# Embedding lookup, three-layer compressed interaction network and top MLP

A Trainium2 kernel in raw Bass, and a series of changes to it. Each change is traced through the code, then its result is given.

The gpsimd engine gathers embedding rows for 16 groups of 32 samples into `raw`; the sync engine stores them to `x_dram` and reloads them into `rota`, from which it makes rotated copies in `rota` and `rotb`. Per group, the vector engine forms pairwise products in `z`, and the tensor engine contracts them into `l0acc` and then multiplies the result, split into high and low parts, by `w1` through the four PSUM banks of `yq`, over 64 slots of 4 tiles by 16 quads. The vector and scalar engines scale each quad by `xs` out of `yq`; the scalar engine's first quad of a tile goes straight into `acc_p`, and its other results pass through three `tmp` slots to be added by gpsimd, or by the vector engine for the `MIXED` quad. One further bank, `gx`, carries the transposes, the layer-2 products and the sums in a fixed order under `gx_ready` and `gx_taken`. Counting semaphores with thresholds computed from group, tile and quad order everything, and the top layers follow after the last group.

## The inputs

The reference program's inputs, by name, type and shape:

~~~text
dense_ctx: float32 [512, 16]
ids: int32 [512, 64]
tbl_0: float32 [12500, 16]
tbl_1: float32 [1000, 16]
tbl_2: float32 [1000, 16]
tbl_3: float32 [125000, 16]
tbl_4: float32 [12500, 16]
tbl_5: float32 [1250, 16]
tbl_6: float32 [12500, 16]
tbl_7: float32 [125000, 16]
tbl_8: float32 [1000, 16]
tbl_9: float32 [1250, 16]
tbl_10: float32 [125000, 16]
tbl_11: float32 [12500, 16]
tbl_12: float32 [1250, 16]
tbl_13: float32 [125000, 16]
tbl_14: float32 [1250, 16]
tbl_15: float32 [1000, 16]
tbl_16: float32 [1250, 16]
tbl_17: float32 [1250, 16]
tbl_18: float32 [12500, 16]
tbl_19: float32 [1000, 16]
tbl_20: float32 [12500, 16]
tbl_21: float32 [12500, 16]
tbl_22: float32 [12500, 16]
tbl_23: float32 [125000, 16]
tbl_24: float32 [1250, 16]
tbl_25: float32 [12500, 16]
tbl_26: float32 [125000, 16]
tbl_27: float32 [1000, 16]
tbl_28: float32 [1250, 16]
tbl_29: float32 [1000, 16]
tbl_30: float32 [125000, 16]
tbl_31: float32 [1250, 16]
tbl_32: float32 [125000, 16]
tbl_33: float32 [12500, 16]
tbl_34: float32 [125000, 16]
tbl_35: float32 [1000, 16]
tbl_36: float32 [1250, 16]
tbl_37: float32 [1000, 16]
tbl_38: float32 [12500, 16]
tbl_39: float32 [12500, 16]
tbl_40: float32 [1250, 16]
tbl_41: float32 [125000, 16]
tbl_42: float32 [125000, 16]
tbl_43: float32 [12500, 16]
tbl_44: float32 [1250, 16]
tbl_45: float32 [1000, 16]
tbl_46: float32 [12500, 16]
tbl_47: float32 [125000, 16]
tbl_48: float32 [12500, 16]
tbl_49: float32 [1000, 16]
tbl_50: float32 [125000, 16]
tbl_51: float32 [12500, 16]
tbl_52: float32 [12500, 16]
tbl_53: float32 [1000, 16]
tbl_54: float32 [12500, 16]
tbl_55: float32 [1250, 16]
tbl_56: float32 [1000, 16]
tbl_57: float32 [1000, 16]
tbl_58: float32 [1000, 16]
tbl_59: float32 [1250, 16]
tbl_60: float32 [12500, 16]
tbl_61: float32 [1250, 16]
tbl_62: float32 [1250, 16]
tbl_63: float32 [1000, 16]
W_top1: float32 [400, 512]
b_top1: float32 [512]
W_top2: float32 [512, 256]
b_top2: float32 [256]
W_top3: float32 [256, 1]
L0_rec_W0: float32 [4096, 128]
L0_rec_W1: float32 [8192, 128]
L0_rec_W2: float32 [8192, 128]
~~~

## The kernel

This version passes the check below.

~~~python
from contextlib import ExitStack
import numpy as np
import concourse.bass as bass
from concourse import mybir
ALU = mybir.AluOpType
ACT = mybir.ActivationFunctionType
AX = mybir.AxisListType
F32 = mybir.dt.float32
F32R = mybir.dt.float32r
I32 = mybir.dt.int32
P = 128
B = 512
F = 64
D = 16
N = 128
COLS = 512
SAMPLES = COLS // D
GROUPS = B // SAMPLES
TILES = COLS // P
TS = P // D
BLOCK = 4
BLOCKS = GROUPS // BLOCK
H1, H2 = 512, 256
QUAD = 4
QUADS = F // QUAD
SLOTS = TILES * QUADS
YBANKS = 4
ROTA = 5
ROTB = 4
TILES0 = [(kb, a) for kb in range(ROTB) for a in range(ROTA if kb == 0 else ROTA - 1)]
NT0 = len(TILES0)
ZBUFS = 3
ZHBUFS = 2
SPLIT = range(1, NT0, 2)
NSPLIT = len(SPLIT)
MIXED = [8]
DVE_QUADS = [q for q in range(QUADS) if q % 2 == 0]
ACT_QUADS = [q for q in range(QUADS) if q % 2 == 1 or q in MIXED]
POOL_QUADS = [q for q in range(QUADS) if q % 2 == 1][1:]
ND, NA, ADDS = len(DVE_QUADS), len(ACT_QUADS), len(POOL_QUADS)
TMPS = 3
FOLD_AFTER = {DVE_QUADS[1]: 0, DVE_QUADS[3]: 1, DVE_QUADS[4]: 2}
HIGH_SLOT = 5
LOW_SLOT = 10
XS3_SLOT = 4
XT_SLOT = 8
X_OUT_SLOT = 9
L0_SLOT = [18 + (n * 40) // (NT0 - 1) for n in range(NT0)]
Z_SLOT = [s - 8 for s in L0_SLOT]
ZHI_SLOT = [s - 6 for s in L0_SLOT]
ZLO_SLOT = [s - 4 for s in L0_SLOT]
COPY_SLOT = {2: 0, 3: 1, 4: 2}
HIGH0_SLOT = 59
LOW0_SLOT = 60
SUM_SLOT = 12
G_SLOT = 12
G_OUT_SLOT = 13
H_SLOT = 18
H_OUT_SLOT = 19
GX_USES = 2 + TILES
LEAD = 1
GX_END = GROUPS * GX_USES + BLOCKS - 2 + LEAD
def quads_before(quads, slot):
    return slot // QUADS * len(quads) + sum(q < slot % QUADS for q in quads)
AHEAD_D = LEAD - quads_before(DVE_QUADS, 1 - YBANKS)
AHEAD_A = LEAD - quads_before(ACT_QUADS, 1 - YBANKS)
def halves_done(k, quads):
    return k * (2 * TILES * ND) + 2 * (quads + AHEAD_D)
def act_done(k, quads):
    return k * (TILES * NA) + (quads + AHEAD_A)
def adds_done(k, adds):
    return k * (TILES * ADDS) + (adds + LEAD)
def folds_done(k, folds):
    return k * (3 * TILES) + (folds + LEAD)
def gx_count(k, block, uses):
    return k * GX_USES + block + (uses + LEAD)
def tmp_slot(t, a):
    return (t * (NA - 1) + a - 1) % TMPS
def in_loops(eng, group, phase):
    with eng.Fori(0, BLOCKS - 1, 1) as block:
        with eng.Fori(0, BLOCK, 1) as q:
            group(eng.snap(block * BLOCK + q), q, block, True)
        phase(block)
    last = BLOCKS - 1
    with eng.Fori(0, BLOCK - 1, 1) as q:
        group(eng.snap(q + last * BLOCK), q, last, True)
    group(GROUPS - 1, BLOCK - 1, last, False)
def dlrm(nc, tables, ids, id_base, mask, eye, w0a, w0b, w1, w2, dense, wt1, bt1, wt2, bt2, wt3, y):
    x_dram = nc.dram_tensor("x_scratch", (GROUPS, F, COLS), F32, kind="Internal").ap()
    with ExitStack() as ctx:
        def sb(name, shape, dt=F32):
            return ctx.enter_context(nc.sbuf_tensor(name, shape, dt))
        def psum(name, shape):
            return ctx.enter_context(nc.psum_tensor(name, shape, F32))
        def sem(name):
            return ctx.enter_context(nc.semaphore(name))
        h0sum = sb("h0sum", [P, B])
        h1sum = sb("h1sum", [P, SAMPLES + B])
        h2sum = sb("h2sum", [P, TS + B])
        ident = sb("ident", [P, P])
        rota = sb("rota", [P, ROTA, COLS])
        rotb = sb("rotb", [P, ROTB, COLS])
        w1_hi = sb("w1_hi", [P, F * N], F32R)
        w1_lo = sb("w1_lo", [P, F * N], F32R)
        w2_sb = sb("w2_sb", [P, F, N])
        w0 = sb("w0", [P, NT0 - NSPLIT, N])
        w0_hi = sb("w0_hi", [P, NSPLIT, N], F32R)
        w0_lo = sb("w0_lo", [P, NSPLIT, N], F32R)
        gbuf = sb("gbuf", [P, F, P + TS])
        base_sb = sb("base_sb", [P, D], I32)
        idx = sb("idx", [P, (GROUPS + 1) * D], I32)
        idx_now = sb("idx_now", [P, D], I32)
        raw = sb("raw", [P, D * D])
        xnext = sb("xnext", [P, TILES, F])
        xs = sb("xs", [P, TILES, F])
        mask_sb = sb("mask_sb", [P, TS])
        bd = sb("bd", [P, TS, F])
        z = sb("z", [P, ZBUFS, COLS])
        z_hi = sb("z_hi", [P, ZHBUFS, COLS], F32R)
        z_lo = sb("z_lo", [P, ZHBUFS, COLS], F32R)
        h0_hi = sb("h0_hi", [P, COLS], F32R)
        h0_lo = sb("h0_lo", [P, COLS], F32R)
        tmp = sb("tmp", [P, TMPS, QUAD * N])
        acc_d = sb("acc_d", [P, 2, QUAD * N])
        acc_p = sb("acc_p", [P, 2, QUAD * N])
        h1 = sb("h1", [P, TILES, N])
        yq = psum("yq", [P, YBANKS, QUAD * N])
        l0acc = psum("l0acc", [P, COLS])
        gx = psum("gx", [P, COLS])
        ids_in = sem("ids_in")
        idx_ready = sem("idx_ready")
        consts_in = sem("consts_in")
        w0_in = sem("w0_in")
        w0_summed = sem("w0_summed")
        w0_hi_ready = sem("w0_hi_ready")
        w0_ready = sem("w0_ready")
        w1_in = [sem("w1_in0"), sem("w1_in1")]
        w1_hi_ready = sem("w1_hi_ready")
        w1_lo_ready = sem("w1_lo_ready")
        w2_in = sem("w2_in")
        looked_up = sem("looked_up")
        idx_staged = sem("idx_staged")
        x_written = sem("x_written")
        xt_in = sem("xt_in")
        rotb_in = [sem(f"rotb_in{kb}") for kb in range(ROTB)]
        rota_in = [None] + [sem(f"rota_in{a}") for a in range(1, ROTA)]
        z_ready = sem("z_ready")
        z_used = sem("z_used")
        z_hi_ready = sem("z_hi_ready")
        z_lo_ready = sem("z_lo_ready")
        h0_hi_ready = sem("h0_hi_ready")
        h0_lo_ready = sem("h0_lo_ready")
        h0_summed = sem("h0_summed")
        xs_ready = sem("xs_ready")
        bd_ready = sem("bd_ready")
        y_ready = sem("y_ready")
        dve_half = sem("dve_half")
        act_quad = sem("act_quad")
        pool_add = sem("pool_add")
        fold = sem("fold")
        gx_ready = sem("gx_ready")
        gx_taken = sem("gx_taken")
        zeroed = sem("zeroed")
        first_x_out = sem("first_x_out")
        bd_zeroed = sem("bd_zeroed")
        weights_in = sem("weights_in")
        dense_turned = sem("dense_turned")
        dense_ready = sem("dense_ready")
        lin1 = sem("lin1")
        hid1_ready = sem("hid1_ready")
        lin2 = sem("lin2")
        hid2_ready = sem("hid2_ready")
        lin3 = sem("lin3")
        y_in_sbuf = sem("y_in_sbuf")
        y_out = sem("y_out")
        a_flat, b_flat = rota[:].rearrange("p a c -> p (a c)"), rotb[:].rearrange("p a c -> p (a c)")
        small = H1 + B + B // P * D
        wt1_sb = a_flat[:, 0:3 * H1].rearrange("p (k f) -> p k f", f=H1)
        wt2_sb = a_flat[:, 3 * H1:3 * H1 + H1 // P * H2].rearrange("p (k f) -> p k f", f=H2)
        wt1d_sb = b_flat[0:D, 0:H1]
        dense_t = b_flat[0:D, H1:H1 + B]
        dense_sb = b_flat[:, H1 + B:small].rearrange("p (b d) -> p b d", d=D)
        bt1_sb = b_flat[:, small:small + H1 // P]
        bt2_sb = b_flat[:, small + H1 // P:small + (H1 + H2) // P]
        wt3_sb = b_flat[:, small + (H1 + H2) // P:small + (H1 + 2 * H2) // P]
        hid1 = [acc_d[:, 0, :], acc_d[:, 1, :], acc_p[:, 0, :], acc_p[:, 1, :]]
        hid2 = [z[:, 0, :], z[:, 1, :]]
        y_sb = z[0:1, 2, :]
        lin2_bank = [gx, l0acc]
        w1_view = w1.rearrange("(i j) n -> j i n", j=P)
        w2_view = w2.rearrange("(i j) n -> j i n", j=P)
        start = gbuf[:].rearrange("p i b -> p (i b)")
        w0a_sb = start[:, 0:NT0 * N].rearrange("p (t n) -> p t n", n=N)
        w0b_sb = start[:, NT0 * N:2 * NT0 * N].rearrange("p (t n) -> p t n", n=N)
        ids_sb = start[:, 2 * NT0 * N:2 * NT0 * N + GROUPS * D].bitcast(I32)
        CH = F // 4
        stage = [w2_sb[:, 0:CH, :], w2_sb[:, CH:2 * CH, :]]
        block = ctx.enter_context(nc.Block())
        @block.sync
        def _(sp):
            for r in range(TILES):
                rows = slice(r * SAMPLES, (r + 1) * SAMPLES)
                sp.dma_start(ids_sb[rows, :].rearrange("s (g f) -> s g f", f=D),
                             ids[:, r * D:(r + 1) * D].rearrange("(g s) f -> s g f", s=SAMPLES)).then_inc(ids_in, 16)
            sp.dma_start(base_sb[:], id_base).then_inc(ids_in, 16)
            sp.dma_start(ident[:], eye).then_inc(consts_in, 16)
            sp.dma_start(mask_sb[:], mask).then_inc(consts_in, 16)
            sp.dma_start(w0a_sb, w0a).then_inc(w0_in, 16)
            sp.dma_start(w0b_sb, w0b).then_inc(w0_in, 16)
            for c in range(2):
                sp.dma_start(stage[c], w1_view[:, c * CH:(c + 1) * CH, :]).then_inc(w1_in[c], 16)
            def bring(g, z_done):
                sp.wait_ge(looked_up, g * (16 * D) + 16 * D)
                dst = x_dram[bass.ds(g, 1), :, :].rearrange("o (r f) (s d) -> (o r) s f d", f=D, d=D)
                for r in range(TILES):
                    sp.dma_start(dst[r], raw[r * SAMPLES:(r + 1) * SAMPLES, :].rearrange("s (f d) -> s f d", d=D)).then_inc(x_written, 16)
                sp.wait_ge(x_written, g * (16 * TILES) + 16 * TILES)
                if z_done is not None:
                    sp.wait_ge(z_ready, z_done)
                for h in range(2):
                    sp.dma_start(rota[h * F:(h + 1) * F, 0, :], x_dram[bass.ds(g, 1), :, :].rearrange("o f c -> (o f) c")).then_inc(xt_in, 16)
                sp.wait_ge(xt_in, g * 32 + 32)
                for kb in range(ROTB):
                    for h in range(2):
                        first = F - 2 * kb - (1 - h)
                        sp.dma_start(rotb[h * F:(h + 1) * F, kb, :], rota[first:first + F, 0, :]).then_inc(rotb_in[kb], 16)
                    for a in range(1, ROTA) if kb == 0 else ():
                        for h in range(2):
                            sp.dma_start(rota[h * F:(h + 1) * F, a, :], rota[8 * a:8 * a + F, 0, :]).then_inc(rota_in[a], 16)
            bring(0, None)
            bring(1, NT0 + LEAD)
            sp.wait_ge(w1_lo_ready, F // CH)
            sp.dma_start(w2_sb[:], w2_view).then_inc(w2_in, 16)
            with sp.Fori(1, GROUPS - 1, 1) as k:
                bring(k + 1, k * NT0 + (NT0 + LEAD))
            sp.wait_ge(z_ready, GROUPS * NT0 + LEAD)
            sp.dma_start(dense_sb, dense.rearrange("(b p) d -> p b d", p=P)).then_inc(weights_in, 16)
            sp.dma_start(wt1_sb, wt1[0:3 * P, :].rearrange("(k p) f -> p k f", p=P)).then_inc(weights_in, 16)
            sp.dma_start(wt1d_sb, wt1[3 * P:3 * P + D, :]).then_inc(weights_in, 16)
            sp.dma_start(wt2_sb, wt2.rearrange("(k p) f -> p k f", p=P)).then_inc(weights_in, 16)
            with nc.allow_non_contiguous_dma(reason="a few hundred words"):
                sp.dma_start(bt1_sb, bt1.rearrange("(k p) -> p k", p=P)).then_inc(weights_in, 16)
                sp.dma_start(bt2_sb, bt2.rearrange("(k p) -> p k", p=P)).then_inc(weights_in, 16)
                sp.dma_start(wt3_sb, wt3.rearrange("(k p) o -> p (k o)", p=P)).then_inc(weights_in, 16)
            sp.wait_ge(y_in_sbuf, 1)
            sp.dma_start(y.rearrange("b o -> o b"), y_sb).then_inc(y_out, 16)
            sp.wait_ge(y_out, 16)
        def lookups(first, last):
            for f in range(first, last):
                nc.gpsimd.indirect_dma_start(out=raw[:, f * D:(f + 1) * D], out_offset=None, in_=tables,
                                             in_offset=bass.IndirectOffsetOnAxis(ap=idx_now[:, f:f + 1], axis=0)).then_inc(looked_up, 16)
        @block.gpsimd
        def _(pool):
            def stage_idx(g):
                nc.gpsimd.tensor_copy(idx_now[:], idx[:, bass.ds(g * D, D)]).then_inc(idx_staged, 1)
                pool.wait_ge(idx_staged, g + 1)
            for s in (pool_add, bd_ready):
                nc.gpsimd.sem_inc(s, LEAD)
            nc.gpsimd.memset(idx[:, GROUPS * D:], 0)
            pool.wait_ge(ids_in, 16 * (TILES + 1))
            nc.gpsimd.tensor_tensor(idx[:, 0:GROUPS * D].rearrange("p (g f) -> p g f", f=D), ids_sb.rearrange("p (g f) -> p g f", f=D),
                                    base_sb[:].unsqueeze(1).to_broadcast([P, GROUPS, D]), ALU.add).then_inc(idx_ready, 1)
            pool.wait_ge(idx_ready, 1)
            stage_idx(0)
            lookups(0, D)
            nc.gpsimd.memset(bd[:], 0.0).then_inc(bd_zeroed, 1)
            pool.wait_ge(x_written, 16 * TILES)
            stage_idx(1)
            lookups(0, D)
            pool.wait_ge(bd_zeroed, 1)
            pool.wait_ge(zeroed, 3)
            pool.wait_ge(consts_in, 32)
            def group(k, q, block_, layer0):
                given = 0
                for t in range(TILES):
                    if layer0 and t == 0:
                        pool.wait_ge(x_written, k * (16 * TILES) + 2 * 16 * TILES)
                        stage_idx(k + 2)
                    for a, quad in enumerate(POOL_QUADS, 1):
                        scaled = ACT_QUADS.index(quad)
                        pool.wait_ge(act_quad, act_done(k, t * NA + scaled + 1))
                        if a > 1:
                            pool.wait_ge(pool_add, adds_done(k, t * ADDS + a - 1))
                        acc = acc_p[:, t % 2, :]
                        nc.gpsimd.tensor_tensor(acc, acc, tmp[:, tmp_slot(t, scaled), :], ALU.add).then_inc(pool_add, 1)
                        if a == ADDS:
                            pool.wait_ge(xs_ready, k * TILES + (t + 1 + LEAD))
                            pool.wait_ge(gx_ready, gx_count(k, block_, ([2, 4, 5, 6] if layer0 else [1, 3, 4, 5])[t]))
                            nc.gpsimd.tensor_tensor(bd[:], xs[:, t:t + 1, :].to_broadcast([P, TS, F]),
                                                    mask_sb[:].unsqueeze(2).to_broadcast([P, TS, F]), ALU.mult).then_inc(bd_ready, 1)
                        upto = min(D, -(-(t * ADDS + a) * D // ((TILES - 1) * ADDS)))
                        if layer0 and upto > given:
                            lookups(given, upto)
                            given = upto
            in_loops(pool, group, lambda block_: None)
            pool.wait_ge(looked_up, (GROUPS + 1) * 16 * D)
        @block.scalar
        def _(act):
            def copy(out, in_, done):
                nc.scalar.activation(out, in_, ACT.Copy).then_inc(done, 1)
            def high(g, part):
                cols = slice(0, 3 * P) if part == 0 else slice(3 * P, COLS)
                copy(h0_hi[:, cols], l0acc[:, cols], h0_hi_ready)
            def z_high(g, n):
                act.wait_ge(z_ready, g * NT0 + (n + 1 + LEAD))
                if not (isinstance(g, int) and g == 0 and n // 2 < ZHBUFS):
                    act.wait_ge(z_used, g * NT0 + max(0, n - 2 * ZHBUFS + 1))
                copy(z_hi[:, n // 2 % ZHBUFS, :], z[:, n % ZBUFS, :], z_hi_ready)
            def x_out(g, uses):
                act.wait_ge(gx_ready, uses)
                act.wait_ge(xs_ready, g * TILES + LEAD)
                copy(xnext[:], gx[:].rearrange("p (t h i) -> p t h i", h=2, i=F)[:, :, 0, :], gx_taken)
            for s in (gx_taken, h0_hi_ready, z_hi_ready):
                nc.scalar.sem_inc(s, LEAD)
            nc.scalar.sem_inc(act_quad, AHEAD_A)
            act.wait_ge(w0_summed, 4)
            copy(w0_hi[:], w0a_sb[:, 1:NT0:2, :], w0_hi_ready)
            for c in range(2):
                act.wait_ge(w1_in[c], 16)
                copy(w1_hi[:, c * CH * N:(c + 1) * CH * N], stage[c].rearrange("p i n -> p (i n)"), w1_hi_ready)
            for c in range(2, F // CH):
                act.wait_ge(w1_lo_ready, c - 1)
                act.dma_start(stage[c % 2], w1_view[:, c * CH:(c + 1) * CH, :]).then_inc(w1_in[c % 2], 16)
            for c in range(2, F // CH):
                act.wait_ge(w1_in[c % 2], 32)
                copy(w1_hi[:, c * CH * N:(c + 1) * CH * N], stage[c % 2].rearrange("p i n -> p (i n)"), w1_hi_ready)
            act.wait_ge(gx_ready, 1)
            copy(xnext[:], gx[:].rearrange("p (t h i) -> p t h i", h=2, i=F)[:, :, 0, :], first_x_out)
            for n in SPLIT:
                z_high(0, n)
            act.wait_ge(z_used, NT0)
            high(0, 0)
            def group(k, q, block_, layer0):
                uses = 0
                for s in range(SLOTS):
                    t, qd = s // QUADS, s % QUADS
                    if qd in ACT_QUADS:
                        a = ACT_QUADS.index(qd)
                        if a == 0:
                            act.wait_ge(xs_ready, k * TILES + (t + 1 + LEAD))
                            act.wait_ge(fold, folds_done(k, max(0, 3 * (t - 1) + 1)))
                            out = acc_p[:, t % 2, :]
                        else:
                            before = t * (NA - 1) + a - 1 - TMPS
                            if before < 0:
                                act.wait_ge(pool_add, adds_done(k, 0))
                                act.wait_ge(dve_half, halves_done(k, LEAD - AHEAD_D))
                            else:
                                tile, quad = before // (NA - 1), ACT_QUADS[before % (NA - 1) + 1]
                                if quad in MIXED:
                                    act.wait_ge(dve_half, halves_done(k, tile * ND + DVE_QUADS.index(quad) + 1))
                                else:
                                    act.wait_ge(pool_add, adds_done(k, tile * ADDS + POOL_QUADS.index(quad) + 1))
                            out = tmp[:, tmp_slot(t, a), :]
                        act.wait_ge(y_ready, k * SLOTS + (s + 1))
                        for m in range(QUAD):
                            i = qd * QUAD + m
                            ins = nc.scalar.activation(out[:, m * N:(m + 1) * N], yq[:, s % YBANKS, m * N:(m + 1) * N],
                                                       ACT.Copy, scale=xs[:, t, i:i + 1])
                        ins.then_inc(act_quad, 1)
                    if s == HIGH_SLOT:
                        act.wait_ge(h0_lo_ready, k * 2 + (1 + LEAD))
                        high(k, 1)
                    if layer0 and s == X_OUT_SLOT:
                        x_out(k + 1, gx_count(k, block_, 1))
                        uses += 1
                    if qd == G_OUT_SLOT:
                        uses += 1
                        act.wait_ge(gx_ready, gx_count(k, block_, uses))
                        copy(gbuf[:, :, bass.ds(q * (TILES * TS) + t * TS, TS)].rearrange("p i s -> p s i"),
                             gx[:].rearrange("p (s i) -> p s i", i=F), gx_taken)
                    if s == H_OUT_SLOT:
                        uses += 1
                        act.wait_ge(gx_ready, gx_count(k, block_, uses))
                        copy(h1sum[:, bass.ds(k * SAMPLES, SAMPLES)], gx[:, 0:SAMPLES], gx_taken)
                    for n in SPLIT if layer0 else ():
                        if s == ZHI_SLOT[n]:
                            z_high(k + 1, n)
                    if layer0 and s == HIGH0_SLOT:
                        act.wait_ge(z_used, k * NT0 + 2 * NT0)
                        act.wait_ge(y_ready, k * SLOTS + 3 * QUADS)
                        high(k + 1, 0)
            def phase(block_):
                act.wait_ge(gx_ready, gx_count(block_ * BLOCK + BLOCK, block_, 1))
                copy(h2sum[:, bass.ds(block_ * P, P)], gx[:, 0:P], gx_taken)
            in_loops(act, group, phase)
            act.wait_ge(dense_turned, 1)
            copy(dense_t, l0acc[0:D, :], dense_ready)
            act.wait_ge(gx_ready, GX_END + 1)
            copy(gbuf[:, :, P:].rearrange("p i s -> p s i"), gx[:].rearrange("p (s i) -> p s i", i=F), gx_taken)
            act.wait_ge(gx_ready, GX_END + 2)
            copy(h1sum[:, B:B + SAMPLES], gx[:, 0:SAMPLES], gx_taken)
            act.wait_ge(gx_ready, GX_END + 3)
            copy(h2sum[:, B - P:], gx[:, 0:P + TS], gx_taken)
            act.wait_ge(weights_in, 16 * 7)
            for m in range(H1 // P):
                act.wait_ge(lin1, m + 1)
                nc.scalar.activation(hid1[m], yq[:, m, :], ACT.Relu, bias=bt1_sb[:, m:m + 1]).then_inc(hid1_ready, 1)
            for m in range(H2 // P):
                act.wait_ge(lin2, m + 1)
                nc.scalar.activation(hid2[m], lin2_bank[m][:], ACT.Relu, bias=bt2_sb[:, m:m + 1]).then_inc(hid2_ready, 1)
        @block.vector
        def _(dve):
            def product(g, n):
                kb, a = TILES0[n]
                if a == 0:
                    dve.wait_ge(rotb_in[kb], g * 32 + 32)
                elif kb == 0:
                    dve.wait_ge(rota_in[a], g * 32 + 32)
                if not (isinstance(g, int) and g == 0 and n < ZBUFS):
                    dve.wait_ge(z_used, g * NT0 + max(0, n - ZBUFS + 1))
                nc.vector.tensor_tensor(z[:, n % ZBUFS, :], rotb[:, kb, :], rota[:, a, :], ALU.mult).then_inc(z_ready, 1)
            def z_low(g, n):
                dve.wait_ge(z_hi_ready, g * NSPLIT + (n // 2 + 1 + LEAD))
                half = n // 2 % ZHBUFS
                nc.vector.tensor_tensor(z_lo[:, half, :], z[:, n % ZBUFS, :], z_hi[:, half, :].bitcast(F32), ALU.subtract).then_inc(z_lo_ready, 1)
            def low(g, part):
                cols = slice(0, 3 * P) if part == 0 else slice(3 * P, COLS)
                dve.wait_ge(h0_hi_ready, g * 2 + (part + 1 + LEAD))
                nc.vector.tensor_tensor(h0_lo[:, cols], l0acc[:, cols], h0_hi[:, cols].bitcast(F32),
                                        ALU.subtract).then_inc(h0_lo_ready, 1)
            def sum_depths(g):
                nc.vector.tensor_reduce(h0sum[:, bass.ds(g * SAMPLES, SAMPLES)], l0acc[:].rearrange("p (s d) -> p s d", d=D),
                                        AX.X, ALU.add).then_inc(h0_summed, 1)
            def scalars(t):
                nc.vector.tensor_copy(xs[:, t, :], xnext[:, t, :]).then_inc(xs_ready, 1)
            for s in (h0_lo_ready, h0_summed, xs_ready, fold, z_ready, z_lo_ready):
                nc.vector.sem_inc(s, LEAD)
            nc.vector.memset(h1[:], 0.0).then_inc(zeroed, 1)
            nc.vector.memset(acc_d[:], 0.0).then_inc(zeroed, 1)
            nc.vector.memset(acc_p[:], 0.0).then_inc(zeroed, 1)
            dve.wait_ge(zeroed, 3)
            nc.vector.sem_inc(dve_half, 2 * AHEAD_D)
            dve.wait_ge(w0_in, 32)
            nc.vector.tensor_tensor(w0a_sb[0:F, 0, :], w0a_sb[0:F, 0, :], w0b_sb[0:F, 0, :], ALU.add).then_inc(w0_summed, 1)
            nc.vector.tensor_tensor(w0a_sb[F:P, NT0 - 1, :], w0a_sb[F:P, NT0 - 1, :], w0b_sb[F:P, NT0 - 1, :], ALU.add).then_inc(w0_summed, 1)
            nc.vector.tensor_tensor(w0a_sb[:, 1:ROTA - 1, :], w0a_sb[:, 1:ROTA - 1, :], w0b_sb[:, 1:ROTA - 1, :], ALU.add).then_inc(w0_summed, 1)
            nc.vector.tensor_tensor(w0a_sb[:, ROTA:NT0 - 1, :], w0a_sb[:, ROTA:NT0 - 1, :], w0b_sb[:, ROTA:NT0 - 1, :],
                                    ALU.add).then_inc(w0_summed, 1)
            dve.wait_ge(w0_summed, 4)
            nc.vector.tensor_copy(w0[:], w0a_sb[:, 0:NT0:2, :]).then_inc(w0_ready, 1)
            dve.wait_ge(w0_hi_ready, 1)
            nc.vector.tensor_tensor(w0_lo[:], w0a_sb[:, 1:NT0:2, :], w0_hi[:].bitcast(F32), ALU.subtract).then_inc(w0_ready, 1)
            def w1_low(c):
                cols = slice(c * CH * N, (c + 1) * CH * N)
                dve.wait_ge(w1_hi_ready, c + 1)
                nc.vector.tensor_tensor(w1_lo[:, cols], stage[c % 2].rearrange("p i n -> p (i n)"), w1_hi[:, cols].bitcast(F32),
                                        ALU.subtract).then_inc(w1_lo_ready, 1)
            for c in range(F // CH):
                w1_low(c)
            for n in range(NT0):
                product(0, n)
                if n - 1 in SPLIT:
                    z_low(0, n - 1)
            dve.wait_ge(first_x_out, 1)
            for t in range(TILES - 1):
                scalars(t)
            low(0, 0)
            def fold_step(k, t, step):
                par, acc, slot = (t + 1) % 2, acc_d[:, (t + 1) % 2, :], (t - 1) % TILES
                if step == 0:
                    dve.wait_ge(pool_add, adds_done(k, t * ADDS))
                    dve.wait_ge(dve_half, halves_done(k, t * ND))
                    nc.vector.tensor_tensor(acc, acc, acc_p[:, par, :], ALU.add).then_inc(fold, 1)
                elif step == 1:
                    dve.wait_ge(fold, folds_done(k, 3 * t + 1))
                    nc.vector.tensor_tensor(acc[:, 0:2 * N], acc[:, 0:2 * N], acc[:, 2 * N:4 * N], ALU.add).then_inc(fold, 1)
                else:
                    dve.wait_ge(fold, folds_done(k, 3 * t + 2))
                    nc.vector.tensor_tensor(h1[:, slot, :], acc[:, 0:N], acc[:, N:2 * N], ALU.add).then_inc(fold, 1)
            def group(k, q_, block_, layer0):
                for s in range(SLOTS):
                    t, q = s // QUADS, s % QUADS
                    if q - 1 in MIXED:
                        j = DVE_QUADS.index(q - 1)
                        dve.wait_ge(act_quad, act_done(k, t * NA + ACT_QUADS.index(q - 1) + 1))
                        dve.wait_ge(dve_half, halves_done(k, t * ND + j))
                        acc = acc_d[:, t % 2, :]
                        nc.vector.tensor_tensor(acc, acc, tmp[:, tmp_slot(t, ACT_QUADS.index(q - 1)), :], ALU.add).then_inc(dve_half, 2)
                    if q in DVE_QUADS and q not in MIXED:
                        j = DVE_QUADS.index(q)
                        dve.wait_ge(y_ready, k * SLOTS + (s + 1))
                        if j == 0:
                            dve.wait_ge(xs_ready, k * TILES + (t + 1 + LEAD))
                            dve.wait_ge(fold, folds_done(k, 3 * t))
                        for m in range(QUAD):
                            i = q * QUAD + m
                            part, out = yq[:, s % YBANKS, m * N:(m + 1) * N], acc_d[:, t % 2, m * N:(m + 1) * N]
                            if j == 0:
                                ins = nc.vector.tensor_scalar(out, part, xs[:, t, i:i + 1], None, ALU.mult)
                            else:
                                if m % 2 == 0:
                                    dve.wait_ge(dve_half, halves_done(k, t * ND + j - 1) + (m // 2 + 1))
                                ins = nc.vector.scalar_tensor_tensor(out=out, in0=part, scalar=xs[:, t, i:i + 1], in1=out,
                                                                     op0=ALU.mult, op1=ALU.add)
                            if m % 2 == 1:
                                ins.then_inc(dve_half, 1)
                    if s == XS3_SLOT:
                        dve.wait_ge(act_quad, act_done(k, 0))
                        dve.wait_ge(dve_half, halves_done(k, 0))
                        dve.wait_ge(bd_ready, k * TILES + LEAD)
                        scalars(TILES - 1)
                    if s == LOW_SLOT:
                        low(k, 1)
                    if s == SUM_SLOT:
                        sum_depths(k)
                    if q in FOLD_AFTER:
                        if FOLD_AFTER[q] == 2:
                            dve.wait_ge(gx_ready, gx_count(k, block_, 0) if t == 0 else gx_count(k, block_, (3 if layer0 else 2) + t - 1))
                        fold_step(k, t, FOLD_AFTER[q])
                    if layer0:
                        for n in range(NT0):
                            if s == Z_SLOT[n]:
                                product(k + 1, n)
                            if s == ZLO_SLOT[n] and n in SPLIT:
                                z_low(k + 1, n)
                        if t == TILES - 1 and q in COPY_SLOT:
                            c = COPY_SLOT[q]
                            dve.wait_ge(act_quad, act_done(k, (c + 1) * NA))
                            dve.wait_ge(dve_half, halves_done(k, (c + 1) * ND))
                            dve.wait_ge(bd_ready, k * TILES + (c + 1 + LEAD))
                            dve.wait_ge(gx_taken, gx_count(k, block_, 1))
                            scalars(c)
                        if s == LOW0_SLOT:
                            low(k + 1, 0)
            in_loops(dve, group, lambda block_: None)
            dve.wait_ge(gx_ready, GX_END)
            for step in range(3):
                fold_step(GROUPS, 0, step)
            dve.wait_ge(lin3, 1)
            nc.vector.tensor_copy(y_sb, yq[0:1, 0, :]).then_inc(y_in_sbuf, 1)
        @block.tensor
        def _(pe):
            def turn(g, taken):
                pe.wait_ge(xt_in, g * 32 + 32)
                if taken is not None:
                    pe.wait_ge(gx_taken, taken)
                for t in range(TILES):
                    ins = nc.tensor.transpose(gx[:, t * P:(t + 1) * P], rota[:, 0, t * P:(t + 1) * P], ident[:])
                ins.then_inc(gx_ready, 1)
            def contract0(g, n):
                if n == 0 and not (isinstance(g, int) and g == 0):
                    pe.wait_ge(h0_lo_ready, g * 2 + LEAD)
                    pe.wait_ge(h0_summed, g + LEAD)
                if n in SPLIT:
                    pe.wait_ge(z_lo_ready, g * NSPLIT + (n // 2 + 1 + LEAD))
                    hi = z_hi[:, n // 2 % ZHBUFS, :]
                    nc.tensor.matmul(l0acc[:], w0_hi[:, n // 2, :], hi, start=False, stop=False)
                    nc.tensor.matmul(l0acc[:], w0_lo[:, n // 2, :], hi, start=False, stop=False)
                    nc.tensor.matmul(l0acc[:], w0_hi[:, n // 2, :], z_lo[:, n // 2 % ZHBUFS, :], start=False, stop=False).then_inc(z_used, 1)
                else:
                    pe.wait_ge(z_ready, g * NT0 + (n + 1 + LEAD))
                    nc.tensor.matmul(l0acc[:], w0[:, n // 2, :], z[:, n % ZBUFS, :],
                                     start=(n == 0), stop=(n == NT0 - 1)).then_inc(z_used, 1)
            def g_product(t):
                nc.tensor.matmul(gx[:], h1[:, (t - 1) % TILES, :], bd[:].rearrange("p s i -> p (s i)"),
                                 start=True, stop=True).then_inc(gx_ready, 1)
            def sum_h1():
                for t in range(TILES):
                    ins = nc.tensor.matmul(gx[:, t * TS:(t + 1) * TS], h1[:, t, :], mask_sb[:], start=True, stop=True)
                ins.then_inc(gx_ready, 1)
            pe.wait_ge(consts_in, 32)
            turn(0, None)
            pe.wait_ge(w0_ready, 2)
            for n in range(NT0):
                contract0(0, n)
            pe.wait_ge(w1_lo_ready, F // CH)
            pe.wait_ge(zeroed, 3)
            pe.wait_ge(first_x_out, 1)
            pe.wait_ge(bd_zeroed, 1)
            def group(k, q_, block_, layer0):
                uses = 0
                for s in range(SLOTS):
                    t, q = s // QUADS, s % QUADS
                    if q == 0:
                        pe.wait_ge(h0_lo_ready, k * 2 + (LEAD + (1 if t < TILES - 1 else 2)))
                    before = s - YBANKS
                    if before % QUADS in DVE_QUADS and before % QUADS not in MIXED:
                        pe.wait_ge(dve_half, halves_done(k, quads_before(DVE_QUADS, before + 1)))
                    else:
                        pe.wait_ge(act_quad, act_done(k, quads_before(ACT_QUADS, before + 1)))
                    lhs = slice(t * P, (t + 1) * P)
                    rhs = slice(q * QUAD * N, (q + 1) * QUAD * N)
                    bank = yq[:, s % YBANKS, :]
                    nc.tensor.matmul(bank, h0_hi[:, lhs], w1_hi[:, rhs], start=True, stop=False)
                    nc.tensor.matmul(bank, h0_hi[:, lhs], w1_lo[:, rhs], start=False, stop=False)
                    nc.tensor.matmul(bank, h0_lo[:, lhs], w1_hi[:, rhs], start=False, stop=True).then_inc(y_ready, 1)
                    if layer0:
                        if s == XT_SLOT:
                            turn(k + 1, gx_count(k, block_, uses))
                            uses += 1
                        for n in range(NT0):
                            if s == L0_SLOT[n]:
                                contract0(k + 1, n)
                    if q == G_SLOT:
                        pe.wait_ge(gx_taken, gx_count(k, block_, uses))
                        pe.wait_ge(fold, folds_done(k, 3 * t + 3))
                        pe.wait_ge(bd_ready, k * TILES + (t + LEAD))
                        g_product(t)
                        uses += 1
                    if s == H_SLOT:
                        pe.wait_ge(gx_taken, gx_count(k, block_, uses))
                        sum_h1()
                        uses += 1
            def phase(block_):
                pe.wait_ge(w2_in, 16)
                pe.wait_ge(gx_taken, gx_count(block_ * BLOCK + BLOCK, block_, 0))
                layer2(P)
            def layer2(samples):
                for i in range(F):
                    ins = nc.tensor.matmul(gx[:, 0:samples], w2_sb[:, i, :], gbuf[:, i, 0:samples], start=(i == 0), stop=(i == F - 1))
                ins.then_inc(gx_ready, 1)
            in_loops(pe, group, phase)
            def lin1_term(ms, weight, features, last=False):
                for m in ms:
                    ins = nc.tensor.matmul(yq[:, m, :], weight[:, m * P:(m + 1) * P], features, start=weight is first_weight, stop=last)
                    if last:
                        ins.then_inc(lin1, 1)
            first_weight = wt1_sb[:, 0, :]
            all_m = range(H1 // P)
            pe.wait_ge(weights_in, 16 * 7)
            pe.wait_ge(h0_lo_ready, GROUPS * 2 + LEAD)
            pe.wait_ge(h0_summed, GROUPS + LEAD)
            for c in range(B // P):
                ins = nc.tensor.transpose(l0acc[0:D, c * P:(c + 1) * P], dense_sb[:, c, :], ident[:])
            ins.then_inc(dense_turned, 1)
            pe.wait_ge(dve_half, halves_done(GROUPS, 0))
            pe.wait_ge(act_quad, act_done(GROUPS, 0))
            lin1_term(all_m, first_weight, h0sum[:])
            pe.wait_ge(gx_taken, GX_END)
            pe.wait_ge(fold, folds_done(GROUPS, 3))
            pe.wait_ge(bd_ready, GROUPS * TILES + LEAD)
            g_product(0)
            pe.wait_ge(dense_ready, 1)
            lin1_term(all_m[:2], wt1d_sb, dense_t)
            pe.wait_ge(gx_taken, GX_END + 1)
            sum_h1()
            lin1_term(all_m[2:], wt1d_sb, dense_t)
            pe.wait_ge(gx_taken, GX_END + 2)
            layer2(P + TS)
            lin1_term(all_m, wt1_sb[:, 1, :], h1sum[:, SAMPLES:])
            pe.wait_ge(gx_taken, GX_END + 3)
            lin1_term(all_m, wt1_sb[:, 2, :], h2sum[:, TS:], last=True)
            for m in range(H2 // P):
                for n in all_m:
                    pe.wait_ge(hid1_ready, n + 1)
                    ins = nc.tensor.matmul(lin2_bank[m][:], wt2_sb[:, n, m * P:(m + 1) * P], hid1[n], start=(n == 0), stop=(n == all_m[-1]))
                ins.then_inc(lin2, 1)
            for m in range(H2 // P):
                pe.wait_ge(hid2_ready, m + 1)
                ins = nc.tensor.matmul(yq[0:1, 0, :], wt3_sb[:, m:m + 1], hid2[m], start=(m == 0), stop=(m == H2 // P - 1))
            ins.then_inc(lin3, 1)
def kernel(**inputs):
    import concourse.bacc as _bacc
    from concourse.bass_utils import run_bass_kernel_spmd as _run
    a = {name: np.ascontiguousarray(x) for name, x in inputs.items()}
    tables = np.concatenate([a[f"tbl_{f}"] for f in range(F)], axis=0)
    starts = np.cumsum([0] + [a[f"tbl_{f}"].shape[0] for f in range(F - 1)]).astype(np.int32)
    id_base = np.repeat(starts.reshape(TILES, D), SAMPLES, axis=0)
    part = np.arange(P)
    shift = np.stack([2 * kb + (part < F) for kb in range(ROTB)], 1)
    first = np.stack([(part + 8 * r) % F for _, r in TILES0], 1)
    second = np.stack([(part - shift[:, kb]) % F for kb, _ in TILES0], 1)
    w0 = a["L0_rec_W0"]
    mask = (part[:, None] // D == np.arange(TS)).astype(np.float32)
    arrays = {
        "tables": tables, "ids": a["ids"], "id_base": id_base, "mask": mask, "eye": np.eye(P, dtype=np.float32),
        "w0a": w0[first * F + second], "w0b": w0[second * F + first], "w1": a["L0_rec_W1"], "w2": a["L0_rec_W2"],
        "dense": a["dense_ctx"], "wt1": a["W_top1"], "bt1": a["b_top1"], "wt2": a["W_top2"], "bt2": a["b_top2"], "wt3": a["W_top3"],
    }
    nc = _bacc.Bacc("TRN2", target_bir_lowering=False, num_devices=1)
    args = [nc.dram_tensor(f"{n}_dram", x.shape, mybir.dt.from_np(x.dtype), kind="ExternalInput").ap() for n, x in arrays.items()]
    args.append(nc.dram_tensor("y_dram", (B, 1), F32, kind="ExternalOutput").ap())
    dlrm(nc, *args)
    r = _run(nc, [{f"{n}_dram": x for n, x in arrays.items()}], core_ids=[0])
    return r.results[0]["y_dram"]
~~~

## The check

Each version is built for the chip and then run in the instruction-level simulator with its race detector on. The run must end, and the outputs must be finite and agree with the reference within bounds. A version can fail by a data race (a PSUM bank conflict among them), a semaphore race, a deadlock, NaN or inf, wrong values, a read of memory that it has not written, or a refusal by the build. The simulator fills memory that was never written with NaN and refuses most reads of bytes that still belong to an earlier tile.

## Change 1, to the kernel above

~~~diff
--- before.py
+++ after.py
@@ -44,7 +44,7 @@
 LOW_SLOT = 10
 XS3_SLOT = 4
 XT_SLOT = 8
-X_OUT_SLOT = 9
+X_OUT_SLOT = 8
 L0_SLOT = [18 + (n * 40) // (NT0 - 1) for n in range(NT0)]
 Z_SLOT = [s - 8 for s in L0_SLOT]
 ZHI_SLOT = [s - 6 for s in L0_SLOT]
@@ -59,6 +59,8 @@
 H_OUT_SLOT = 19
 GX_USES = 2 + TILES
 LEAD = 1
+XPARTS = 2
+X_WRITTEN = 16 * TILES * XPARTS
 GX_END = GROUPS * GX_USES + BLOCKS - 2 + LEAD
 def quads_before(quads, slot):
     return slot // QUADS * len(quads) + sum(q < slot % QUADS for q in quads)
@@ -210,11 +212,14 @@
             for c in range(2):
                 sp.dma_start(stage[c], w1_view[:, c * CH:(c + 1) * CH, :]).then_inc(w1_in[c], 16)
             def bring(g, z_done):
-                sp.wait_ge(looked_up, g * (16 * D) + 16 * D)
                 dst = x_dram[bass.ds(g, 1), :, :].rearrange("o (r f) (s d) -> (o r) s f d", f=D, d=D)
-                for r in range(TILES):
-                    sp.dma_start(dst[r], raw[r * SAMPLES:(r + 1) * SAMPLES, :].rearrange("s (f d) -> s f d", d=D)).then_inc(x_written, 16)
-                sp.wait_ge(x_written, g * (16 * TILES) + 16 * TILES)
+                src = raw[:].rearrange("s (f d) -> s f d", d=D)
+                for part in range(XPARTS):
+                    fields = slice(part * D // XPARTS, (part + 1) * D // XPARTS)
+                    sp.wait_ge(looked_up, g * (16 * D) + 16 * fields.stop)
+                    for r in range(TILES):
+                        sp.dma_start(dst[r][:, fields, :], src[r * SAMPLES:(r + 1) * SAMPLES, fields, :]).then_inc(x_written, 16)
+                sp.wait_ge(x_written, g * X_WRITTEN + X_WRITTEN)
                 if z_done is not None:
                     sp.wait_ge(z_ready, z_done)
                 for h in range(2):
@@ -264,7 +269,7 @@
             stage_idx(0)
             lookups(0, D)
             nc.gpsimd.memset(bd[:], 0.0).then_inc(bd_zeroed, 1)
-            pool.wait_ge(x_written, 16 * TILES)
+            pool.wait_ge(x_written, X_WRITTEN)
             stage_idx(1)
             lookups(0, D)
             pool.wait_ge(bd_zeroed, 1)
@@ -274,7 +279,7 @@
                 given = 0
                 for t in range(TILES):
                     if layer0 and t == 0:
-                        pool.wait_ge(x_written, k * (16 * TILES) + 2 * 16 * TILES)
+                        pool.wait_ge(x_written, k * X_WRITTEN + 2 * X_WRITTEN)
                         stage_idx(k + 2)
                     for a, quad in enumerate(POOL_QUADS, 1):
                         scaled = ACT_QUADS.index(quad)
@@ -303,8 +308,7 @@
                 copy(h0_hi[:, cols], l0acc[:, cols], h0_hi_ready)
             def z_high(g, n):
                 act.wait_ge(z_ready, g * NT0 + (n + 1 + LEAD))
-                if not (isinstance(g, int) and g == 0 and n // 2 < ZHBUFS):
-                    act.wait_ge(z_used, g * NT0 + max(0, n - 2 * ZHBUFS + 1))
+                act.wait_ge(z_used, g * NT0 + max(0, n - 2 * ZHBUFS + 1))
                 copy(z_hi[:, n // 2 % ZHBUFS, :], z[:, n % ZBUFS, :], z_hi_ready)
             def x_out(g, uses):
                 act.wait_ge(gx_ready, uses)
@@ -326,8 +330,6 @@
                 copy(w1_hi[:, c * CH * N:(c + 1) * CH * N], stage[c % 2].rearrange("p i n -> p (i n)"), w1_hi_ready)
             act.wait_ge(gx_ready, 1)
             copy(xnext[:], gx[:].rearrange("p (t h i) -> p t h i", h=2, i=F)[:, :, 0, :], first_x_out)
-            for n in SPLIT:
-                z_high(0, n)
             act.wait_ge(z_used, NT0)
             high(0, 0)
             def group(k, q, block_, layer0):
@@ -411,7 +413,7 @@
                     dve.wait_ge(z_used, g * NT0 + max(0, n - ZBUFS + 1))
                 nc.vector.tensor_tensor(z[:, n % ZBUFS, :], rotb[:, kb, :], rota[:, a, :], ALU.mult).then_inc(z_ready, 1)
             def z_low(g, n):
-                dve.wait_ge(z_hi_ready, g * NSPLIT + (n // 2 + 1 + LEAD))
+                dve.wait_ge(z_hi_ready, (g - 1) * NSPLIT + (n // 2 + 1 + LEAD))
                 half = n // 2 % ZHBUFS
                 nc.vector.tensor_tensor(z_lo[:, half, :], z[:, n % ZBUFS, :], z_hi[:, half, :].bitcast(F32), ALU.subtract).then_inc(z_lo_ready, 1)
             def low(g, part):
@@ -450,8 +452,6 @@
                 w1_low(c)
             for n in range(NT0):
                 product(0, n)
-                if n - 1 in SPLIT:
-                    z_low(0, n - 1)
             dve.wait_ge(first_x_out, 1)
             for t in range(TILES - 1):
                 scalars(t)
@@ -542,8 +542,11 @@
                 if n == 0 and not (isinstance(g, int) and g == 0):
                     pe.wait_ge(h0_lo_ready, g * 2 + LEAD)
                     pe.wait_ge(h0_summed, g + LEAD)
-                if n in SPLIT:
-                    pe.wait_ge(z_lo_ready, g * NSPLIT + (n // 2 + 1 + LEAD))
+                if isinstance(g, int) and g == 0:
+                    pe.wait_ge(z_ready, n + 1 + LEAD)
+                    nc.tensor.matmul(l0acc[:], w0a_sb[:, n, :], z[:, n % ZBUFS, :], start=(n == 0), stop=(n == NT0 - 1)).then_inc(z_used, 1)
+                elif n in SPLIT:
+                    pe.wait_ge(z_lo_ready, (g - 1) * NSPLIT + (n // 2 + 1 + LEAD))
                     hi = z_hi[:, n // 2 % ZHBUFS, :]
                     nc.tensor.matmul(l0acc[:], w0_hi[:, n // 2, :], hi, start=False, stop=False)
                     nc.tensor.matmul(l0acc[:], w0_lo[:, n // 2, :], hi, start=False, stop=False)
@@ -561,9 +564,10 @@
                 ins.then_inc(gx_ready, 1)
             pe.wait_ge(consts_in, 32)
             turn(0, None)
-            pe.wait_ge(w0_ready, 2)
+            pe.wait_ge(w0_summed, 4)
             for n in range(NT0):
                 contract0(0, n)
+            pe.wait_ge(w0_ready, 2)
             pe.wait_ge(w1_lo_ready, F // CH)
             pe.wait_ge(zeroed, 3)
             pe.wait_ge(first_x_out, 1)
~~~

The change writes `raw` to `x_dram` in two field halves, runs the first group's `contract0` directly on `w0a_sb` and `z`, and moves `X_OUT_SLOT` to 8. Two things are to be checked: whether each `looked_up` threshold guarantees that the gathers of the fields being written have landed in `raw`, and whether `w0a_sb` is summed before, and stays intact in `gbuf` through, those matmuls.

`lookups(0, D)` issues sixteen indirect DMAs with no wait between them; lookup `f` fills `raw[:, f * D:(f + 1) * D]` and adds 16 to `looked_up`. For `g` = 0 the sync engine waits for 16 * 8 = 128 before storing fields 0 to 7, and for 256 before fields 8 to 15. The Trainium skill's page on DMA bandwidth and descriptors states that the 16 arrives as single increments from engines that finish independently, so DMAs in flight on one semaphore mix their counts. 256 needs every lookup. 128 is also reached by eight increments from each of the sixteen lookups.

Four additions raise `w0_summed` to 4, which the tensor engine awaits before `contract0(0, n)`. `w0a_sb` lies in `gbuf`, next written by the scalar engine's `G_OUT_SLOT` copy, behind a `gx_ready` from a `g_product` issued after these seventeen matmuls. This place holds.

The wait for 128 is a semaphore race: the first store can send words of `raw` that have not landed.

Verdict: it fails with a semaphore race.

Result: the version failed with a semaphore race.

~~~text
SemaphoreRace: SP (I-64) waits for semaphore $112 looked_up >= 128, which can be met by Pool (I-239) (incremented it to 16), Pool (I-242) (incremented it to 32), Pool (I-245) (incremented it to 48), Pool (I-248) (incremented it to 64), Pool (I-251) (incremented it to 80), Pool (I-254) (incremented it to 96), Pool (I-257) (incremented it to 112), Pool (I-260) (incremented it to 128) and also by Pool (I-263) (incremented it to 144), Pool (I-266) (incremented it to 160), Pool (I-269) (incremented it to 176), Pool (I-272) (incremented it to 192), Pool (I-275) (incremented it to 208), Pool (I-278) (incremented it to 224), Pool (I-281) (incremented it to 240), Pool (I-284) (incremented it to 256): on hardware the wait may pass after either.
~~~

## Change 2, to the kernel above

~~~diff
--- before.py
+++ after.py
@@ -611,44 +611,81 @@
                     ins = nc.tensor.matmul(gx[:, 0:samples], w2_sb[:, i, :], gbuf[:, i, 0:samples], start=(i == 0), stop=(i == F - 1))
                 ins.then_inc(gx_ready, 1)
             in_loops(pe, group, phase)
-            def lin1_term(ms, weight, features, last=False):
-                for m in ms:
-                    ins = nc.tensor.matmul(yq[:, m, :], weight[:, m * P:(m + 1) * P], features, start=weight is first_weight, stop=last)
-                    if last:
-                        ins.then_inc(lin1, 1)
-            first_weight = wt1_sb[:, 0, :]
-            all_m = range(H1 // P)
-            pe.wait_ge(weights_in, 16 * 7)
-            pe.wait_ge(h0_lo_ready, GROUPS * 2 + LEAD)
-            pe.wait_ge(h0_summed, GROUPS + LEAD)
-            for c in range(B // P):
-                ins = nc.tensor.transpose(l0acc[0:D, c * P:(c + 1) * P], dense_sb[:, c, :], ident[:])
-            ins.then_inc(dense_turned, 1)
-            pe.wait_ge(dve_half, halves_done(GROUPS, 0))
-            pe.wait_ge(act_quad, act_done(GROUPS, 0))
-            lin1_term(all_m, first_weight, h0sum[:])
             pe.wait_ge(gx_taken, GX_END)
             pe.wait_ge(fold, folds_done(GROUPS, 3))
             pe.wait_ge(bd_ready, GROUPS * TILES + LEAD)
             g_product(0)
-            pe.wait_ge(dense_ready, 1)
-            lin1_term(all_m[:2], wt1d_sb, dense_t)
             pe.wait_ge(gx_taken, GX_END + 1)
             sum_h1()
-            lin1_term(all_m[2:], wt1d_sb, dense_t)
             pe.wait_ge(gx_taken, GX_END + 2)
             layer2(P + TS)
-            lin1_term(all_m, wt1_sb[:, 1, :], h1sum[:, SAMPLES:])
-            pe.wait_ge(gx_taken, GX_END + 3)
-            lin1_term(all_m, wt1_sb[:, 2, :], h2sum[:, TS:], last=True)
+def mlp(nc, keep, weights, weights_in, y):
+    with ExitStack() as ctx:
+        def sb(name, shape, dt=F32):
+            return ctx.enter_context(nc.sbuf_tensor(name, shape, dt))
+        def sem(name):
+            return ctx.enter_context(nc.semaphore(name))
+        Q = B // P
+        wt1_sb, wt2_sb, wt3_sb, wt1d_sb = weights["wt1"], weights["wt2"], weights["wt3"], weights["wt1d"]
+        bt1_sb, bt2_sb, dense_sb, dense_t = weights["bt1"], weights["bt2"], weights["dense"], weights["dense_t"]
+        hid1 = sb("hid1", [P, H1 // P, B])
+        hid2 = sb("hid2", [P, H2 // P, B])
+        y_sb = sb("y_sb", [1, B])
+        ps = ctx.enter_context(nc.psum_tensor("ps", [P, 8, B], F32))
+        dense_turned = sem("dense_turned")
+        dense_ready = sem("dense_ready")
+        lin1 = sem("lin1")
+        hid1_ready = sem("hid1_ready")
+        lin2 = sem("lin2")
+        hid2_ready = sem("hid2_ready")
+        lin3 = sem("lin3")
+        y_in_sbuf = sem("y_in_sbuf")
+        y_out = sem("y_out")
+        block = ctx.enter_context(nc.Block())
+        @block.sync
+        def _(sp):
+            sp.wait_ge(y_in_sbuf, 1)
+            sp.dma_start(y.rearrange("b o -> o b"), y_sb[:]).then_inc(y_out, 16)
+            sp.wait_ge(y_out, 16)
+        @block.scalar
+        def _(act):
+            act.wait_ge(weights_in, 16 * 7)
+            act.wait_ge(dense_turned, 1)
+            nc.scalar.activation(dense_t, ps[0:D, 7, :], ACT.Copy).then_inc(dense_ready, 1)
+            for m in range(H1 // P):
+                act.wait_ge(lin1, m + 1)
+                nc.scalar.activation(hid1[:, m, :], ps[:, m, :], ACT.Relu, bias=bt1_sb[:, m:m + 1]).then_inc(hid1_ready, 1)
             for m in range(H2 // P):
-                for n in all_m:
+                act.wait_ge(lin2, m + 1)
+                nc.scalar.activation(hid2[:, m, :], ps[:, 4 + m, :], ACT.Relu, bias=bt2_sb[:, m:m + 1]).then_inc(hid2_ready, 1)
+        @block.vector
+        def _(dve):
+            dve.wait_ge(lin3, 1)
+            nc.vector.tensor_copy(y_sb[:], ps[0:1, 6, :]).then_inc(y_in_sbuf, 1)
+        @block.tensor
+        def _(pe):
+            pe.wait_ge(weights_in, 16 * 7)
+            for c in range(Q):
+                ins = nc.tensor.transpose(ps[0:D, 7, c * P:(c + 1) * P], dense_sb[:, c, :], keep["ident"][:])
+            ins.then_inc(dense_turned, 1)
+            for m in range(H1 // P):
+                cols = slice(m * P, (m + 1) * P)
+                terms = [(wt1_sb[:, 0, cols], keep["h0sum"][:]), (wt1_sb[:, 1, cols], keep["h1sum"][:, SAMPLES:]),
+                         (wt1_sb[:, 2, cols], keep["h2sum"][:, TS:]), (wt1d_sb[:, cols], dense_t)]
+                for n, (w, x) in enumerate(terms):
+                    if m == 0 and n == 3:
+                        pe.wait_ge(dense_ready, 1)
+                    ins = nc.tensor.matmul(ps[:, m, :], w, x, start=(n == 0), stop=(n == 3))
+                ins.then_inc(lin1, 1)
+            for m in range(H2 // P):
+                for n in range(H1 // P):
                     pe.wait_ge(hid1_ready, n + 1)
-                    ins = nc.tensor.matmul(lin2_bank[m][:], wt2_sb[:, n, m * P:(m + 1) * P], hid1[n], start=(n == 0), stop=(n == all_m[-1]))
+                    ins = nc.tensor.matmul(ps[:, 4 + m, :], wt2_sb[:, n, m * P:(m + 1) * P], hid1[:, n, :],
+                                           start=(n == 0), stop=(n == H1 // P - 1))
                 ins.then_inc(lin2, 1)
             for m in range(H2 // P):
                 pe.wait_ge(hid2_ready, m + 1)
-                ins = nc.tensor.matmul(yq[0:1, 0, :], wt3_sb[:, m:m + 1], hid2[m], start=(m == 0), stop=(m == H2 // P - 1))
+                ins = nc.tensor.matmul(ps[0:1, 6, :], wt3_sb[:, m:m + 1], hid2[:, m, :], start=(m == 0), stop=(m == H2 // P - 1))
             ins.then_inc(lin3, 1)
 def kernel(**inputs):
     import concourse.bacc as _bacc
~~~

The change takes the top layers out of `dlrm`'s tensor block and places them in a new function, `mlp`, with its own buffers, semaphores and block. Two things are to be checked: whether every wait left in `dlrm` on `dense_turned`, `lin1`, `lin2`, `lin3` and `y_in_sbuf` has an increment that reaches it, and whether `mlp` is invoked with the tensors it needs so that `y` is written.

After `in_loops` the scalar engine still begins with `act.wait_ge(dense_turned, 1)`. The line `ins.then_inc(dense_turned, 1)` left `dlrm` with the transposes, so the count stays 0. Behind that wait stand the copies that raise `gx_taken` past `GX_END` = 16 * 6 + 4 - 2 + 1 = 99. The tensor engine passes `pe.wait_ge(gx_taken, GX_END)`, issues `g_product(0)` and waits for 100, which the blocked copy into `gbuf[:, :, P:]` was to give. `lin1`, `lin2` and `lin3` have lost their increments in `dlrm` too: the vector engine stops at `dve.wait_ge(lin3, 1)`, its copy never raises `y_in_sbuf`, and the sync engine stops there at 0 of 1.

`mlp` allocates new semaphores under the same names, so its increments belong to other objects. `kernel` builds the program with `dlrm(nc, *args)` alone; `mlp` is only defined, and its `keep` and `weights` are not constructed, so none of its instructions is emitted.

The scalar, tensor, vector and sync engines stay parked and `y` is not written: a deadlock.

Verdict: it deadlocks.

Result: the version deadlocked.

~~~text
DeadlockException: Deadlock detected!
simulate(): machine quiescent with 45 timeline(s) still parked — deadlock:
  core 0 I-192: parked on SemWait { wait: SyncWait { sync_type: semaphore, id: 151, ant_name: Some("y_in_sbuf"), wait_mode: sem_ge_imm, wait_value: Some(1), wait_reg: None }, receive_overhead_ns: 0 }
  core 0 I-2330: parked on SemWait { wait: SyncWait { sync_type: semaphore, id: 144, ant_name: Some("dense_turned"), wait_mode: sem_ge_imm, wait_value: Some(1), wait_reg: None }, receive_overhead_ns: 8 }
  core 0 I-2332: parked on DeviceAcquire { device: Engine { engine: Activation, component: WAIT_STAGE }, role: OTHER, parts: DeviceParts { mask: 65535, mode: 0 } }
  core 0 I-2334: parked on DeviceAcquire { device: Engine { engine: Activation, component: WAIT_STAGE }, role: OTHER, parts: DeviceParts { mask: 65535, mode: 0 } }
[cut]
~~~

## Change 3, to the kernel above

~~~diff
--- before.py
+++ after.py
@@ -53,8 +53,8 @@
 HIGH0_SLOT = 59
 LOW0_SLOT = 60
 SUM_SLOT = 12
-G_SLOT = 12
-G_OUT_SLOT = 13
+G_SLOT = 13
+G_OUT_SLOT = 15
 H_SLOT = 18
 H_OUT_SLOT = 19
 GX_USES = 2 + TILES
@@ -75,7 +75,7 @@
 def gx_count(k, block, uses):
     return k * GX_USES + block + (uses + LEAD)
 def tmp_slot(t, a):
-    return (t * (NA - 1) + a - 1) % TMPS
+    return (t * ADDS + a - 1) % TMPS
 def in_loops(eng, group, phase):
     with eng.Fori(0, BLOCKS - 1, 1) as block:
         with eng.Fori(0, BLOCK, 1) as q:
~~~

The change moves `G_SLOT` to 13 and `G_OUT_SLOT` to 15, and makes `tmp_slot` advance by `ADDS` per tile instead of `NA - 1`. Two things are to be checked: whether the uses of `gx` keep one order across `gx_ready` and `gx_taken` without a circular wait, and whether the wait before each write of `tmp` covers the last reader of the slot that `tmp_slot` returns.

In a group with layer 0 the tensor engine fills `gx` at slots 8 (`turn`), 13, 18 (`sum_h1`), 29, 45 and 61; the scalar engine empties it at 9, 15, 19, 31, 47 and 63. The order is the same on both sides, and each `gx_taken` wait points at a copy in an earlier slot. `sum_h1` at 18 needs the copy at 15, which needs `gx_ready` from 13 and `y_ready` from 15. No circle forms.

The scalar engine writes NA - 1 = 8 `tmp` quads per tile, and `before = t * (NA - 1) + a - 1 - TMPS` names the write three earlier. `tmp_slot` now advances by 7. In tile 0, `a` = 6, 7, 8 (quads 11, 13, 15) take slots 2, 0, 1. Tile 1, `a` = 1 (quad 3) takes 7 % 3 = 1, but its `before` is 5, quad 11, so it waits for `adds_done(k, 5)`.

Slot 1 was last read by gpsimd's seventh addition, quad 15. Tile 1's earlier `fold` wait reaches back only to `adds_done(k, 0)`. The activation overwrites `tmp` slot 1 unordered with that read: a data race.

Verdict: it fails with a data race.

Result: the version failed with a data race.

~~~text
RaceCondition: Single-core race (core 0)
WRITE(tmp) without proper synchronization with prior op READ(tmp) which is Pool instruction #55, but this WRITE is only synchronized with Pool instructions through #52.
Prior Instruction I-402 :  PL TensorTensor wait:S[pool_add]>=R[Pool_tmp_399] out=[dt.float32@acc_p_set:[[1024, 128], [1, 512]]] in=[dt.float32@acc_p_set:[[1024, 128], [1, 512]], dt.float32@tmp_set+512:[[1536, 128], [1, 512]]] op=AluOpType.add  update:S[pool_add]++1
Current Instruction I-1214 : ACT Activation wait:S[y_ready]>=R[Activation_tmp_1211] out=[dt.float32@tmp_set+512:[[1536, 128], [1, 128]]] in=[dt.float32@yq_set+1536:[[2048, 128], [1, 128]], 0, dt.float32@xs_set+76:[[256, 128], [1, 1]], 0] func=ActivationFunctionType.Copy 
~~~
